# A change to a kernel

A Trainium2 kernel in raw Bass. Each change is traced through the code before it is run; then its result is given, and at the end why.

## The inputs

From the reference program:

~~~python
kernel_name = 'mk_metaformer_d4_conv_nhwc256_r4_f9f41d'
~~~

The reference program's inputs, by name, type and shape:

~~~text
x: float32 [2, 16, 16, 64]
L0_conv_in_proj_w: float32 [64, 256]
L0_conv_conv_w: float32 [128, 128, 3, 3]
L0_conv_conv_b: float32 [128]
L0_conv_xproj_w: float32 [192, 128]
L0_conv_dt_w: float32 [4, 128, 16]
L0_conv_dt_b: float32 [4, 128]
L0_conv_A_logs: float32 [4, 128, 16]
L0_conv_Ds: float32 [4, 128]
L0_conv_out_proj_w: float32 [128, 64]
L0_ffn_Wr: float32 [64, 8]
L0_ffn_br: float32 [8]
L0_ffn_ln_g: float32 [8, 64]
L0_ffn_ln_b: float32 [8, 64]
L0_ffn_W1: float32 [8, 64, 256]
L0_ffn_b1: float32 [8, 256]
L0_ffn_W2: float32 [8, 256, 64]
L0_ffn_b2: float32 [8, 64]
L1_conv_qkv_w: float32 [192, 64]
L1_conv_qkv_b: float32 [192]
L1_conv_proj_w: float32 [64, 64]
L1_conv_proj_b: float32 [64]
L1_conv_rpb: float32 [8, 13, 13]
L1_ffn_Wg: float32 [64, 8]
L1_ffn_bg: float32 [8]
L1_ffn_W1: float32 [8, 64, 256]
L1_ffn_b1: float32 [8, 256]
L1_ffn_W2: float32 [8, 256, 64]
L1_ffn_b2: float32 [8, 64]
L2_conv_W1: float32 [64, 16]
L2_conv_b1: float32 [16]
L2_conv_W2: float32 [16, 36]
L2_conv_b2: float32 [36]
L2_ffn_gate_w: float32 [64, 8]
L2_ffn_gate_b: float32 [8]
L2_ffn_w1: float32 [8, 64, 256]
L2_ffn_b1: float32 [8, 256]
L2_ffn_w2: float32 [8, 256, 64]
L2_ffn_b2: float32 [8, 64]
L3_conv_W: float32 [64, 64]
L3_ffn_gate_w: float32 [64, 16]
L3_ffn_gate_b: float32 [16]
L3_ffn_w1: float32 [16, 64, 128]
L3_ffn_w2: float32 [16, 64, 128]
L3_ffn_w3: float32 [16, 128, 64]
~~~

## The kernel

This version passes the check below. Parts that the changes do not touch are left out, as marked.

~~~python
from contextlib import ExitStack
import concourse.bass as bass
from concourse import mybir
import numpy as np
ALU = mybir.AluOpType
ACT = mybir.ActivationFunctionType
F32 = mybir.dt.float32
BF16 = mybir.dt.bfloat16
X_AXIS = mybir.AxisListType.X
P = 128
BATCH, SIDE, CH = 2, 16, 64
TOKENS = BATCH * SIDE * SIDE
TB = TOKENS // P
HALVES = P // CH
# ... lines 15 to 17 left out
INNER, STATE, RANK, DIRS = 128, 16, 16, 4
# ... lines 19 to 21 left out
SEQ = SIDE * SIDE
PARTS = 3
PAIRS_PER_DIR = GROUPS * PER_GROUP // 2
PAIRS = DIRS * PAIRS_PER_DIR
# ... lines 26 to 29 left out
KEYS = KEY_ROWS * SIDE
KEY_HALF = KEYS // 2
# ... lines 32 to 35 left out
TAP_BLOCKS = [(0, 1), (4, 5), (6, 7), (3, 2), (8,)]
CAPACITY = 80
E_OF = [8, 8, 8, 16]
# ... lines 39 to 45 stand in the diff
LOG_C2, LOG_C1, LOG_C0 = 0.32755528, -1.5263569653, 3.0529197377
def build(nc, d, out):
    ctx = ExitStack()
    with ctx:
        def sb(name, shape, dt=F32):
            return ctx.enter_context(nc.sbuf_tensor(name, shape, dt))
        def sem(name):
            return ctx.enter_context(nc.semaphore(name))
        ps = ctx.enter_context(nc.psum_tensor("ps", [P, 8, BANK], F32))
        def bank(i):
            return ps[:, i, :]
        def decay_banks(i):
            return ps[:, 2 * (i % 2):2 * (i % 2) + 2, :]
        def gate_bank(j):
            return 5 if j == 2 else 1 + 2 * (j % 2)
        def turn_bank(n, image):
            return bank((0, 5 if n % 2 else 1)[image])
# ... lines 63 to 83 left out
        def col(name, i=0):
            o = COLS_AT[name][0] + i
            return cols[:, o:o + 1]
# ... lines 87 to 89 left out
        def row(name):
            o, n = ROWS_AT[name]
            return rows[:, o:o + n]
        x = sb("x", [P, 9, TB, CH])
        xn = sb("xn", [P, TB, HALVES * CH])
        xt = sb("xt", [P, TOKENS])
        stats = sb("stats", [P, TB, 6])
        mv = sb("mv", [P, TB, 2])
# ... lines 98 to 103 stand in the diff
        aneg = sb("aneg", [P, 64])
        w_out = sb("w_out", [P, CH])
        idle = sb("idle", [P, 512], BF16)
# ... lines 107 to 118 left out
        def view(at, n):
            return arena[:, at:at + n]
# ... lines 121 to 129 left out
        w_xdt = view(28544, DIRS * P)[0:RANK].rearrange("p (k c) -> p k c", k=DIRS)
        w_dt = view(29056, DIRS * P)[0:RANK].rearrange("p (k c) -> p k c", k=DIRS)
        w_fdt = view(29568, DIRS * P).rearrange("p (k c) -> p k c", k=DIRS)
        d_mix = view(30080, 2 * P).rearrange("p (k c) -> p k c", k=2)
        alog = view(30592, P)[0:64]
# ... lines 135 to 155 stand in the diff
        sm = view(5120, 16 * KEYS).rearrange("p (r k) -> p r k", r=16)
        pr = view(7936, 16 * KEYS).rearrange("p (r k) -> p r k", r=16)
        pt = view(23688, 4 * 512)[0:KEY_HALF].rearrange("p (r l) -> p r l", r=4)
        vz = view(26248, 2048)[0:KEY_HALF].rearrange("p (u h c) -> p u h c", u=8, h=HEADS)
        at = view(28296, 1024).rearrange("p (a l) -> p a l", a=2)
# ... lines 161 to 163 left out
        lg = sb("lg", [P, 64]); dl = sb("dl", [P, 64]); c1 = sb("c1", [P, 64]); oh1 = sb("oh1", [P, 64])
# ... lines 165 to 174 left out
        load = {n: sem("l_" + n) for n in LOADS}
        dve_step, pool_step = sem("dve_step"), sem("pool_step")
        var_ready, rstd_ready, ln_ready = sem("var_ready"), sem("rstd_ready"), sem("ln_ready")
        xt_padded, w_i2_padded = sem("xt_padded"), sem("w_i2_padded")
        xt_ps, xt_sb, resid = sem("xt_ps"), [sem("xt_sb_act"), sem("xt_sb_dve")], sem("resid")
        zeroed = sem("zeroed")
        zmax_ready, square_ready, log_at_ready = sem("zmax_ready"), sem("square_ready"), sem("log_at_ready")
        half_c1_set = sem("half_c1_set")
        prep_ps, fdt_ps, aexp_ready, aneg_ready = sem("prep_ps"), sem("fdt_ps"), sem("aexp_ready"), sem("aneg_ready")
        fdt_sb, bias_seen, w1_scaled = sem("fdt_sb"), sem("bias_seen"), sem("w1_scaled")
        xi_ps, z_ps, xp_ready, conv_ps, u0_ready = sem("xi_ps"), sem("z_ps"), sem("xp_ready"), sem("conv_ps"), sem("u0_ready")
        zs_ready = sem("zs_ready")
# ... lines 187 to 194 stand in the diff
        bc_ps, bc_sb, diag_ready = sem("bc_ps"), sem("bc_sb"), sem("diag_ready")
        first_cols_zero = sem("first_cols_zero")
        rest0_ready = [sem("delta_rest"), sem("delta_u_rest")]
        dspread, uspread, exp_done = sem("dspread"), sem("uspread"), sem("exp_done")
        mul_done, scan_done, hc_done, sum_done = sem("mul_done"), sem("scan_done"), sem("hc_done"), sem("sum_done")
        gated_ready, proj_ps = sem("gated_ready"), sem("proj_ps")
        logits, gap, gap_act, w_ready, wt_ps, wt_sb = (sem(n) for n in ("logits", "gap", "gap_act", "w_ready", "wt_ps", "wt_sb"))
        hid_ps, hid_ready, y_ready, wb_ps, wb_sb, comb = (sem(n) for n in ("hid_ps", "hid_ready", "y_ready", "wb_ps", "wb_sb", "comb"))
        acc_ready, out_ps, gate_ready = sem("acc_ready"), sem("out_ps"), sem("gate_ready")
        oh_ready, count_ps = sem("oh_ready"), sem("count_ps")
        bias_ready = sem("bias_ready")
        qk_ps, v_ps, q_sb, k_sb, v_sb = (sem(n) for n in ("qk_ps", "v_ps", "q_sb", "k_sb", "v_sb"))
        score, masked, negmax, prob, pt_ps, pt_sb, pv = (sem(n) for n in ("score", "masked", "negmax", "prob", "pt_ps", "pt_sb", "pv"))
        inverse, normed, apr_ps = (sem(n) for n in ("inverse", "normed", "apr_ps"))
        at_sb = [sem("at_sb_dve"), sem("at_sb_act")]
        ih_ps, ih_sb, pad_ready, wq_ps, prod_ready, inv_ps = (sem(n) for n in ("ih_ps", "ih_sb", "pad_ready", "wq_ps", "prod_ready", "inv_ps"))
        stored = sem("stored")
        block = ctx.enter_context(nc.Block())
        def high(v2d):
            return v2d.bitcast(BF16).rearrange("p (l two) -> p l two", two=2)[:, :, 1]
        def tiles(v, n=TB):
            return v.rearrange("p (t e) -> p t e", t=n)
        def spread_last(v, n):
            return v.unsqueeze(2).to_broadcast([v.shape[0], v.shape[1], n])
        def probs_copy(eng, h, g):
# ... lines 220 to 222 left out
            src, dst = bank(5 + g)[0:KEY_HALF], pt[:, 2 * (h % 2) + g]
            if g == 0:
                eng.activation(dst, src, ACT.Copy).then_inc(pt_sb[0], 1)
            else:
                eng.tensor_copy(dst, src).then_inc(pt_sb[1], 1)
        pt_sb = [sem("pt_sb_act"), sem("pt_sb_dve")]
        qz_ready = [sem("qz_ready_dve"), sem("qz_ready_act")]
# ... lines 230 to 233 left out
        def delta_u(eng, k):
# ... lines 235 to 238 left out
            eng.tensor_tensor(dd[:, k, 1], dd[:, k, 0], u[:, k], ALU.mult).then_inc(u_made(k)[0], 1)
        def u_made(k):
            return delta_u_ready[k // 2], k % 2 + 1
        def lost(eng, k):
            eng.wait_ge(z1_ready, k + 1)
            eng.tensor_tensor(z1[k], zmax[:, k], z1[k], ALU.subtract).then_inc(lost_ready, 1)
        def log1p(eng, k):
# ... lines 246 to 248 left out
            eng.tensor_tensor(z1[k], z1[k], dd[:, k, 1], ALU.add).then_inc(log1p_ready[on], 1)
        def part(eng, k, r):
# ... lines 251 to 257 left out
            src = (dd[:, k] if r == 0 else res[:, k % 2, 0]).rearrange("p v l -> p (v l)")
# ... lines 259 to 262 left out
        def _(sp):
            def get(name, dst, src):
                sp.dma_start(dst, src).then_inc(load[name], 16)
# ... lines 266 to 269 left out
            get("alog", alog, d["alog"])
            get("w_xdt", w_xdt, d["w_xdt"])
            get("w_dt", w_dt, d["w_dt"])
            get("w_conv", w_conv, d["w_conv"])
# ... lines 274 to 280 stand in the diff
            get("w2_0", w2[0], d["w2_0"])
            get("rpb", bias[:], d["rpb"])
            get("w_qk", w_qk[:], d["w_qk"])
            get("w_v", w_v[:], d["w_v"])
            get("w_pr", w_pr[:], d["w_pr"])
            get("w_i1", w_i1[:], d["w_i1"])
# ... lines 287 to 300 stand in the diff
        @block.gpsimd
        def _(pool):
            def rsqrt(n):
                w = 2 if n == 1 else 1
                pool.wait_ge(var_ready, n + 1)
                pool.tensor_tensor(rstd[:, 0:w], ve[:, 0:w], mhalf[:, 0:w], ALU.pow).then_inc(rstd_ready, 1)
            pool.memset(mhalf[:], -0.5).then_inc(pool_step, 1)
            pool.memset(idle[:], 0.0).then_inc(pool_step, 1)
            pool.memset(xt[:], 0.0).then_inc(xt_padded, 1)
            pool.memset(xp, 0.0).then_inc(zeroed, 1)
            pool.memset(log_from[:], LOG_FROM).then_inc(zeroed, 1)
            pool.memset(half_c1[:], LOG_C1 / 2).then_inc(half_c1_set, 1)
# ... lines 313 to 319 stand in the diff
                if i == 0:
                    pool.wait_ge(bc_sb, 2)
                elif i % PAIRS_PER_DIR == 0:
                    pool.wait_ge(bc_sb, 2 * k + 2)
                if i >= HC_SLOTS:
                    pool.wait_ge(sum_done, (i - HC_SLOTS) // 2 + 1)
                pool.wait_ge(scan_done, i + 1)
                c_all = bc[:, k, 1].unsqueeze(1).to_broadcast([P, 2, 2 * SEQ])
                pool.tensor_tensor(hc[:, i % HC_SLOTS], states[i % 4], c_all, ALU.mult).then_inc(hc_done, 1)
# ... lines 329 to 333 left out
                    delta_u(pool, {9: 2, 13: 3}[i])
                if i in (4, 10, 18):
# ... lines 336 to 371 stand in the diff
                        w = pr[:, TB * (h % 4):TB * (h % 4) + TB]
                        pool.tensor_tensor(w, w, spread_last(rrec[:, TB * h:TB * h + TB], KEYS), ALU.mult).then_inc(normed, 1)
        @block.scalar
        def _(act):
            act.wait_ge(xt_padded, 1)
            def turned(n):
# ... lines 378 to 387 stand in the diff
            act.activation(zs, bank(2), ACT.Silu).then_inc(zs_ready, 1)
            act.wait_ge(load["cols"], 16)
            act.wait_ge(conv_ps, 1)
            act.activation(u[:, 0], bank(3), ACT.Silu, bias=col("conv_b")).then_inc(u0_ready, 1)
            act.preload_act_table_set("natural_log_exp_and_others")
            act.wait_ge(zeroed, 2)
            act.activation(log_at[:], log_from[:], ACT.Ln, bias=1.0).then_inc(log_at_ready, 1)
            def bc_copy(q):
# ... lines 396 to 398 left out
                act.activation(bc[:, q // 2, q % 2], bank(7), ACT.Copy).then_inc(bc_sb, 1)
            def log_of(k):
                act.wait_ge(zmax_ready, k + 1)
                act.activation(dd[:, k, 1], zmax[:, k], ACT.Ln, bias=1.0).then_inc(log_ready, 1)
            def square(k):
                act.wait_ge(zmin_ready, k + 1)
                act.activation(z_[k], zmin[k], ACT.Square, bias=half_c1[:]).then_inc(square_ready, 1)
            for k in range(DIRS):
                act.wait_ge(dts_ps, k + 1)
                act.activation(dd[:, k, 1], bank(k), ACT.Abs, bias=col("dt_b", k)).then_inc(abs_ready, 1)
                act.wait_ge(abs_ready, k + 1)
                act.activation(z_[k], dd[:, k, 1], ACT.Exp, scale=-1.0).then_inc(z_ready, 1)
                act.activation(dd[:, k, 0], bank(k), ACT.Relu, bias=col("dt_b", k)).then_inc(relu_ready, 1)
                if k == 0:
                    log_of(0)
                if k == 2:
                    act.wait_ge(rev_ps, 1)
                    act.activation(u[:, 1], bank(5), ACT.Copy).then_inc(u_back_ready, 1)
                if k == 1:
# ... lines 418 to 421 left out
                    act.activation(aneg[:], aexp[:], ACT.Copy, scale=-1.0).then_inc(aneg_ready, 1)
            bc_copy(1)
            act.wait_ge(half_c1_set, 1)
            for i in range(PAIRS):
# ... lines 426 to 428 left out
                for s, (g, m) in enumerate(pair_tiles[i]):
# ... lines 430 to 432 left out
                    act.activation(a, a, ACT.Exp, scale=aneg[:, q:q + 1]).then_inc(exp_done, 1)
                if i == 0:
                    act.activation(grid(u[:, 3]), columns_first(u[:, 1]), ACT.Copy).then_inc(u_back_ready, 1)
                if i in (1, 4, 5):
                    log_of({1: 1, 4: 2, 5: 3}[i])
# ... lines 438 to 447 stand in the diff
                    act.wait_ge(hid_ps, base + j + 1)
                    if j >= RING:
                        act.wait_ge(y_ready, base_w + (j - RING) // 4 + 1)
                    p, q = divmod(j, 4)
# ... lines 452 to 477 stand in the diff
            act.wait_ge(b1f_ready, 1)
            experts(0, ACT.Gelu)
# ... lines 480 to 482 left out
            act.activation(qf, bank(1), ACT.Identity, bias=col("q_b")).then_inc(q_sb, 1)
            act.wait_ge(q_sb, 1)
            for h in range(1, HEADS, 2):
                act.activation(qz[:, h], qf, ACT.Copy, scale=head_mask[:, h:h + 1]).then_inc(qz_ready[1], 1)
# ... lines 487 to 497 left out
            act.activation(at[:, 1], bank(7), ACT.Copy).then_inc(at_sb[1], 1)
            act.preload_act_table(ACT.Gelu)
            turned(3)
# ... lines 501 to 507 stand in the diff
                           xt[0:CH].rearrange("p (b h w) -> p b h w", b=2, h=SIDE), ACT.Copy).then_inc(pad_ready, 1)
# ... lines 509 to 519 stand in the diff
            for j in range(16):
                act.wait_ge(hid_ps, 48 + j + 1)
                if j >= 2:
                    act.wait_ge(hid_ready, 48 + j - 1)
                act.activation(gate[:, j % 2], bank(gate_bank(j)), ACT.Silu).then_inc(gate_ready, 1)
                if j == 2:
                    act.wait_ge(gap, 4)
                    act.activation(th[:], m2[:], ACT.Tanh, scale=-0.5).then_inc(gap_act, 1)
# ... lines 528 to 532 left out
        def _(pe):
# ... lines 534 to 546 left out
            def turned(n):
                for side in range(2):
                    pe.wait_ge(xt_sb[side], n + 1)
            def got(*names):
                for n in names:
                    pe.wait_ge(load[n], 16)
# ... lines 553 to 563 left out
            pe.matmul(bank(1), w_in[:, 0:INNER], xt[:], start=True, stop=True).then_inc(xi_ps, 1)
            pe.matmul(bank(2), w_in[:, INNER:], xt[:], start=True, stop=True).then_inc(z_ps, 1)
# ... lines 566 to 588 left out
            dts(3)
            pe.wait_ge(diag_ready, 1)
# ... lines 591 to 603 stand in the diff
            def in_parts(i, v, part):
                k = i // PAIRS_PER_DIR
                whole = dd[:, k, v] if part == 0 else res[:, k % 2, part - 1, v]
                return high(whole)
            def spread_part(i, v, part):
                done = []
                for s, (g, m) in enumerate(pair_tiles[i]):
                    rows_ = slice(32 * g, 32 * g + 32)
                    src = in_parts(i, v, part)[rows_]
                    if v == 0:
                        src = src.rearrange("p (b l) -> p b l", b=2)[:, :, 1:SEQ]
# ... lines 615 to 624 left out
            def split_known(i, v):
                k, first = divmod(i, PAIRS_PER_DIR)
# ... lines 627 to 645 left out
            def sum_states(q):
                for i in (2 * q, 2 * q + 1):
                    if i < PAIRS - HC_ON_DVE:
                        pe.wait_ge(hc_done, i + 1)
                    else:
                        pe.wait_ge(hc_last, i + 1 - (PAIRS - HC_ON_DVE))
# ... lines 652 to 654 left out
                last.then_inc(sum_done, 1)
# ... lines 656 to 658 left out
            pe.wait_ge(first_cols_zero, 1)
# ... lines 660 to 675 left out
            pe.wait_ge(mul_done, PAIRS)
# ... lines 677 to 682 left out
            last.then_inc(proj_ps, 1)
            def experts(f):
# ... lines 685 to 695 stand in the diff
                    last = pe.matmul(bank(7)[:, t * e_n:(t + 1) * e_n], xt[:, t * P:(t + 1) * P], wr[f][:], start=True, stop=True)
                last.then_inc(logits, 1)
# ... lines 698 to 741 stand in the diff
                        if between and q == per // 2:
                            weights(p)
                        j = per * p + q
                        blk = 4 * p + 2 * (q % 2) + q // 2 if f < 3 else j
                        pe.wait_ge(hid_ready, base + j + 1)
                        o = CH * (q % 2)
                        last = pe.matmul(ps[o:o + CH, 5 + p % 2, :], w2[f][:, blk], hid[:, j % RING],
                                         start=(q < 2), stop=(q >= per - 2), skip_group_check=True)
                    last.then_inc(y_ready, 1)
                def weights_turn():
                    pe.wait_ge(w_ready, f + 1)
                    for t in range(TB):
                        last = pe.transpose(bank(7).bitcast(BF16)[0:PARTS * e_n, t * P:(t + 1) * P],
                                            wp[:, t, 0:PARTS * e_n], ident16)
# ... lines 756 to 761 stand in the diff
                    pe.matmul(bank(7), spread_w[e_n][0:PARTS * e_n, p], wt[0:PARTS * e_n, :], start=True, stop=True).then_inc(wb_ps, 1)
                hidden(0)
                if f == 2:
                    pe.wait_ge(oh_ready, 1)
                    for t in range(TB):
                        for t2 in range(t + 1):
# ... lines 768 to 783 stand in the diff
                              start=(t == 0), stop=False, skip_group_check=True)
                pe.wait_ge(comb, base_w + pairs)
                for t in range(TB):
                    last = pe.matmul(bank(0)[:, t * CH:(t + 1) * CH], tmp[:, (pairs - 1) % 2, t * P:(t + 1) * P], stack_i,
# ... lines 788 to 793 left out
            for a in range(2):
                pe.matmul(bank(1 + a), w_qk[:, a], xt[:], start=True, stop=True).then_inc(qk_ps, 1)
# ... lines 796 to 879 left out
        def _(dve):
# ... lines 881 to 886 left out
            def link(ins):
                mark(ins)
                settle()
            def norm(n):
                src = x[:, n]
# ... lines 892 to 901 left out
                if n == 1:
                    link(dve.tensor_scalar(ve[:, 0], mv[:, :, 1], EPS[n], None, ALU.add))
                    link(dve.reciprocal(sq[:], ve[:, 0]))
                    link(dve.tensor_tensor(sq[:], sq[:], mv[:, :, 1], ALU.mult))
                    dve.tensor_scalar(ve[:, 1], sq[:], EPS[1], None, ALU.add).then_inc(var_ready, 1)
                else:
# ... lines 908 to 923 stand in the diff
            norm(0)
            dve.wait_ge(zeroed, 1)
# ... lines 926 to 941 left out
            def bounded(k):
                dve.wait_ge(z_ready, k + 1)
                dve.tensor_scalar(zmax[:, k], z_[k], LOG_FROM, None, ALU.max).then_inc(zmax_ready, 1)
                dve.tensor_scalar(zmin[k], z_[k], LOG_FROM, None, ALU.min).then_inc(zmin_ready, 1)
                dve.wait_ge(zmax_ready, k + 1)
                dve.tensor_scalar(z1[k], zmax[:, k], 1.0, -1.0, ALU.add, ALU.add).then_inc(z1_ready, 1)
# ... lines 948 to 958 left out
            def delta(k):
# ... lines 960 to 964 left out
                dve.scalar_tensor_tensor(out=dd[:, k, 0], in0=z_[k], scalar=LOG_C2, in1=z1[k],
                                         op0=ALU.mult, op1=ALU.add).then_inc(delta_ready, 1)
# ... lines 967 to 972 left out
            def first_rests(v):
                for r in range(2):
                    if r:
                        dve.wait_ge(rest0_ready[v], 1)
                    src = dd[:, 0, v] if r == 0 else res[:, 0, 0, v]
                    dve.tensor_tensor(res[:, 0, r, v], src, high(src), ALU.subtract).then_inc(rest0_ready[v], 1)
# ... lines 979 to 983 left out
            def times_b(i):
# ... lines 985 to 990 left out
                dve.tensor_tensor(states[i % 4], ps[:, 4:6, :], b_all, ALU.mult).then_inc(mul_done, 1)
            times_b(0)
            for i in range(PAIRS):
# ... lines 994 to 999 left out
                dve.tensor_tensor_scan(h, decay_banks(i).rearrange("p s l -> p (s l)"), h,
                                       0.0, ALU.mult, ALU.add).then_inc(scan_done, 1)
# ... lines 1002 to 1010 left out
            for i in range(PAIRS - HC_ON_DVE, PAIRS):
                dve.wait_ge(scan_done, i + 1)
                dve.wait_ge(sum_done, (i - HC_SLOTS) // 2 + 1)
                dve.tensor_tensor(hc[:, i % HC_SLOTS], states[i % 4], c_all, ALU.mult).then_inc(hc_last, 1)
            dve.wait_ge(bias_seen, 1)
            dve.tensor_tensor(b1f[:], bank(7)[:, 0:16], colv("b1_0"), ALU.add).then_inc(b1f_ready, 1)
            dve.wait_ge(sum_done, PAIRS // 2)
            dve.wait_ge(zs_ready, 1)
            dve.tensor_tensor(gated, bank(6), zs, ALU.mult).then_inc(gated_ready, 1)
            def add(n, src, sem_, count):
                dve.wait_ge(sem_, count)
# ... lines 1022 to 1033 stand in the diff
                        gate_mul(j)
            def router(f):
                e_n = E_OF[f]
# ... lines 1037 to 1043 stand in the diff
                                              op0=ALU.is_ge, op1=ALU.mult))
                link(dve.tensor_reduce(i1[:], tiles(c1[:, 0:n]), X_AXIS, ALU.max))
                gate_muls(f, 0, 1)
# ... lines 1047 to 1059 left out
                else:
                    link(dve.scalar_tensor_tensor(out=d2[:, 0:n], in0=oh1[:, 0:n], scalar=-BIG, in1=dl[:, 0:n],
                                                  op0=ALU.mult, op1=ALU.add))
                    dve.tensor_reduce(m2[:], tiles(d2[:, 0:n]), X_AXIS, ALU.max).then_inc(gap, 1)
# ... lines 1064 to 1080 left out
                dve.tensor_tensor(wp[:, :, 2 * e_n:3 * e_n], r3, wp[:, :, e_n:2 * e_n], ALU.subtract).then_inc(w_ready, 1)
                dve.wait_ge(wt_ps, f + 1)
                dve.tensor_copy(wt[0:PARTS * e_n, :], bank(7).bitcast(BF16)[0:PARTS * e_n, 0:TOKENS]).then_inc(wt_sb, 1)
            def combine(f, p):
                base_w, pairs = 4 * f, E_OF[f] // 2
                dve.wait_ge(wb_sb, base_w + p + 1)
                dve.wait_ge(y_ready, base_w + p + 1)
                o = acc if p == 0 else tmp[:, p % 2]
                b2 = col(f"b2_{f}", p) if f < 3 else 0.0
                dve.scalar_tensor_tensor(out=o, in0=bank(5 + p % 2), scalar=b2, in1=wb[:, p],
                                         op0=ALU.add, op1=ALU.mult).then_inc(comb, 1)
                if 0 < p < pairs - 1:
                    dve.wait_ge(comb, base_w + p + 1)
# ... lines 1094 to 1098 left out
            def finish(f):
# ... lines 1100 to 1110 left out
                dve.tensor_tensor(x[:, n + 1], x[:, n], nan_a.rearrange("p (t c) -> p t c", t=TB), ALU.add).then_inc(resid, 1)
# ... lines 1112 to 1118 left out
            dve.tensor_scalar(kf, bank(2), col("k_b"), None, ALU.add).then_inc(k_sb, 1)
            dve.wait_ge(q_sb, 1)
            for h in range(0, HEADS, 2):
# ... lines 1122 to 1128 stand in the diff
            xb = nan_a.rearrange("p (t c) -> p t c", t=TB)
            mark(dve.tensor_tensor(xb, x[:, 2], pr_b, ALU.add))
            dve.wait_ge(bias_ready, 2)
# ... lines 1132 to 1134 left out
            for h in range(HEADS):
                for t in range(TB):
# ... lines 1137 to 1141 left out
                    dve.tensor_tensor_reduce(sm[:, unit % 16], bank(1 + (unit // 2) % 4)[:, o:o + KEYS], bias[:, t % 2, h],
                                             1.0, -3.0e38, ALU.add, ALU.max, mx[:, unit:unit + 1]).then_inc(masked, 1)
# ... lines 1144 to 1153 left out
            probs_copy(dve, HEADS - 2, 1)
            probs_copy(dve, HEADS - 1, 1)
            dve.wait_ge(apr_ps, 1)
# ... lines 1157 to 1163 stand in the diff
            finish(1)
# ... lines 1165 to 1171 stand in the diff
            for r, taps in enumerate(TAP_BLOCKS):
                dve.wait_ge(wq_ps, r + 1)
                whole = len(taps) == 2 and taps[1] == taps[0] + 1
                for half, tap in enumerate(taps[:1] if whole else taps):
                    dy, dx = divmod(tap, 3)
                    rows_ = slice(0, P) if whole else slice(CH * half, CH * half + CH)
                    dx -= half
                    last = dve.tensor_tensor(grid(prod[rows_, r]), grid(bank(2 + r)[rows_]),
                                             xpp[rows_, :, dy:dy + SIDE, dx:dx + SIDE], ALU.mult)
# ... lines 1181 to 1187 stand in the diff
            finish(2)
# ... lines 1189 to 1195 stand in the diff
                    dve.wait_ge(y_ready, 12 + (j - RING) // 2 + 1)
                dve.tensor_tensor(hid[:, j % RING], gate[:, j % 2], bank(gate_bank(j) + 1), ALU.mult).then_inc(hid_ready, 1)
# ... lines 1198 to 1205 left out
    at, o = {}, 0
    for n, s in sizes:
        at[n] = (o, s)
# ... lines 1209 to 1211 left out
                            ("tap_sum", 5 * CH), ("window", 2 * KEYS), ("head_mask", HEADS), ("rank8", TB * 8), ("rank16", TB * 16)])
C16_AT, C16_COLS = _places([("ident", P), ("tri", P), ("ones", P), ("spread", PER_GROUP * P),
# ... lines 1214 to 1220 stand in the diff
ARENA = 27136 + (HC_SLOTS + 2) * 1024
def scan_order():
    return np.arange(INNER)
# ... lines 1224 to 1226 left out
        for half, tap in enumerate(taps):
# ... lines 1228 to 1260 left out
        for part in range(P // 32):
# ... lines 1262 to 1264 left out
    for e_n in (8, 16):
# ... lines 1266 to 1271 left out
def lay_out(a):
# ... lines 1273 to 1281 left out
    half = xproj.shape[0] // 2
    o["w_xdt"] = np.stack([xproj[half * (k // 2) + RANK * (k % 2):][:RANK] for k in range(DIRS)], 1)
    o["w_dt"] = a["L0_conv_dt_w"].transpose(2, 0, 1)
    o["w_bc"] = np.stack([np.stack([np.tile(xproj[half * (k // 2) + 2 * RANK + 2 * STATE * v + STATE * (k % 2):][:STATE].T, (1, TILE_CH))
                                    for v in range(2)], 1) for k in range(DIRS)], 1)
# ... lines 1287 to 1296 stand in the diff
    i, key = np.arange(P)[:, None], np.arange(KEYS)
    o["rpb"] = np.zeros((P, 2, HEADS, KEYS), np.float32)
# ... lines 1299 to 1303 left out
        token, at = np.nonzero(near)
# ... lines 1305 to 1314 left out
    of = np.where(rows < 0, 0, rows // (TAPS * CH // INV_GROUPS) * TAPS + rows % TAPS)
# ... lines 1316 to 1320 left out
    c["ds"][:] = a["L0_conv_Ds"].T
    c["ds"][:, 1::2] = c["ds"][::-1, 1::2]
    for f, n in enumerate(("L0_ffn_b1", "L1_ffn_b1", "L2_ffn_b1")):
        c[f"b1_{f}"][:] = a[n].reshape(16, P).T
# ... lines 1325 to 1332 stand in the diff
    return {n: np.ascontiguousarray(v) for n, v in o.items()}
def kernel(**inputs):
# ... lines 1335 to 1344 left out
~~~

## The check

Each version is built for the chip and then run in the instruction-level simulator with its race detector on. The run must end, and the outputs must be finite and agree with the reference within bounds. A version can fail by a data race, a semaphore race, a deadlock, NaN or inf, wrong values, a read of memory that it has not written, or a refusal by the build. The simulator fills memory that was never written with NaN and refuses most reads of bytes that still belong to an earlier tile. The race detector takes semaphore waits and drains, with what follows from them, as order. Queue order serves between TensorE's matmuls and transposes, except in the row-tile case below; on another engine it does not order a compute instruction's write after an earlier compute instruction's read, whatever the distance. It also counts as data races, when nothing orders them, two engines on one PSUM bank and 32-partition quadrant, reads included; two matmuls from different row tiles of one tiling mode into one bank and quadrant; and two Pool instructions in which different Q7 cores both read or both write the same 16 partitions, the cores being counted from each operand's start partition. A wait on an engine's compute instruction covers its earlier compute instructions. Most reads of SBUF or PSUM bytes last written under another tensor's name are refused, padding included.

## Change 1, to the kernel above

~~~diff
--- before.py
+++ after.py
@@ -39,7 +39,6 @@
 LN_OF_FFN = [1, 3, 5, 7]
 EPS = [1e-6, 1e-5, 1e-6, 1e-5, 1e-6, 1e-5, 1e-6, 1e-5]
 RING = 8
-W1_CHUNKS = [(1, 0), (2, 0), (3, 0), (3, 2048)]
 HC_ON_DVE = 1
 WARM_NORM = [0, 23, 17, 13, 17, 17, 23, 17]
 LOG_FROM = 2.0 ** -6
@@ -98,6 +97,7 @@
         ve = sb("ve", [P, 2, TB])
         rstd = sb("rstd", [P, 2, TB])
         sq = sb("sq", [P, TB])
+        unscale = sb("unscale", [P, TB])
         mhalf = sb("mhalf", [P, 2, TB])
         w_bc = sb("w_bc", [P, DIRS, 2, P])
         aexp = sb("aexp", [P, 64])
@@ -135,21 +135,15 @@
         hc = view(27136, HC_SLOTS * 1024).rearrange("p (b s l) -> p b s l", b=HC_SLOTS, s=2)
         z_ = [view(25088, 512)] + [sb(f"z_{k}", [P, 512])[:] for k in range(1, DIRS)]
         z1 = [view(30720, 512)] + [sb(f"z1_{k}", [P, 512])[:] for k in range(1, DIRS)]
-        zmax = view(14848, 2048).rearrange("p (k l) -> p k l", k=DIRS)
-        zmin = [view(16896, 512)] + [xn.rearrange("p t c -> p (t c)"), xt[:], sb("zmin_3", [P, 512])[:]]
+        zmax = view(15360, 2048).rearrange("p (k l) -> p k l", k=DIRS)
+        zmin = [view(17408, 512)] + [xn.rearrange("p t c -> p (t c)"), xt[:], sb("zmin_3", [P, 512])[:]]
         gated = view(2560, 512)
         hid = view(0, RING * 512).rearrange("p (r l) -> p r l", r=RING)
         wb = view(4096, 4096).rearrange("p (q l) -> p q l", q=8)
         acc = view(8192, 512)
         tmp = view(8704, 1024).rearrange("p (r l) -> p r l", r=2)
         gate = view(9728, 1024).rearrange("p (r l) -> p r l", r=2)
-        w1 = sb("w1_0", [P, 16 * P])[:]
-        w1_parts = {1: [view(o, 1024).bitcast(BF16) for o in (11264, 12288)],
-                    2: [view(o, 1024).bitcast(BF16) for o in (13312, 14336)],
-                    3: [view(o, 2048).bitcast(BF16) for o in (15360, 17408)]}
-        stage = view(29320, 2048)
-        x_rest = view(31368, 512)
-        x_last = view(31880, 512)
+        w1 = [sb("w1_0", [P, 8 * P])[:], view(11264, 1024), view(12288, 1024), view(13312, 2048)]
         w2 = [sb("w2_0", [P, 16, CH])[:]] + [view(19456 + 1024 * f, 1024).rearrange("p (b c) -> p b c", c=CH) for f in range(3)]
         qf, kf = view(0, 512), view(512, 512)
         qz = view(1024, 4096).rearrange("p (h l) -> p h l", h=HEADS)
@@ -187,8 +181,6 @@
         rev_ps, u_ready, dts_ps, delta_ready = sem("rev_ps"), sem("u_ready"), sem("dts_ps"), sem("delta_ready")
         delta_u_ready, rest_ready = [sem("delta_u_dve"), sem("delta_u_pool")], sem("rest_ready")
         abs_ready, z_ready, log_ready, z1_ready = sem("abs_ready"), sem("z_ready"), sem("log_ready"), sem("z1_ready")
-        w_staged, w_rest, w_split = sem("w_staged"), sem("w_rest"), sem("w_split")
-        x_rest_ready, x_last_ready, x_twice = sem("x_rest_ready"), sem("x_last_ready"), sem("x_twice")
         zmin_ready, u_back_ready = sem("zmin_ready"), sem("u_back_ready")
         b1f_ready, hc_last = sem("b1f_ready"), sem("hc_last")
         lost_ready, log1p_ready, relu_ready = sem("lost_ready"), [sem("log1p_dve"), sem("log1p_pool")], sem("relu_ready")
@@ -274,7 +266,7 @@
             get("w_bc", w_bc[:], d["w_bc"])
             get("c16", c16[:], d["c16"])
             get("rows", rows[:], d["rows"].partition_broadcast(P))
-            get("w1_0", w1[CH:P, :], d["w1_0"])
+            get("w1_0", w1[0], d["w1_0"])
             get("w_out", w_out[:], d["w_out"])
             for f in range(4):
                 get(f"wr_{f}", wr[f][:], d[f"wr_{f}"])
@@ -287,14 +279,11 @@
             sp.wait_ge(w_i2_padded, 1)
             get("w_i2", w_i2[0:INV_HID + 1], d["w_i2"])
             get("w_pt", w_pt[:], d["w_pt"])
+            for f in range(1, 4):
+                get(f"w1_{f}", w1[f], d[f"w1_{f}"])
             sp.wait_ge(sum_done, PAIRS // 2)
-            for c, (f, first) in enumerate(W1_CHUNKS):
-                if c:
-                    sp.wait_ge(w_split, 2 * c)
-                for half in range(2):
-                    sp.dma_start(stage[CH * half:CH * half + CH], d[f"w1_{f}"][:, first:first + 2048]).then_inc(w_staged, 16)
-                if f > c:
-                    get(f"w2_{f}", w2[f], d[f"w2_{f}"])
+            for f in range(1, 4):
+                get(f"w2_{f}", w2[f], d[f"w2_{f}"])
             sp.wait_ge(resid, 8)
             sp.dma_start(out.rearrange("(t p) c -> p t c", p=P), x[:, 8]).then_inc(stored, 16)
             sp.wait_ge(stored, 16)
@@ -313,7 +302,6 @@
             pool.wait_ge(pool_step, 1)
             rsqrt(0)
             pool.memset(w_i2[:], 0.0).then_inc(w_i2_padded, 1)
-            pool.memset(w1[0:CH, :], 0.0).then_inc(zeroed, 1)
             lost(pool, 0)
             for i in range(PAIRS - HC_ON_DVE):
                 k = i // PAIRS_PER_DIR
@@ -336,36 +324,22 @@
                     part(pool, {4: 1, 10: 2, 18: 3}[i], 0)
                 if i in (5, 11, 19):
                     part(pool, {5: 1, 11: 2, 19: 3}[i], 1)
-            def weight_rest(c, step):
-                if step == 0:
-                    pool.wait_ge(w_staged, 32 * (c + 1))
-                else:
-                    pool.wait_ge(w_split, 2 * c + 1)
-                w = stage[CH:P]
-                pool.tensor_tensor(w, w, high(w), ALU.subtract).then_inc(w_rest, 1)
-                pool.wait_ge(w_rest, 2 * c + step + 1)
-            rsqrt(1)
-            pool.wait_ge(rstd_ready, 2)
-            weight_rest(0, 0)
+            pool.wait_ge(hc_last, HC_ON_DVE)
             pool.wait_ge(load["rpb"], 16)
             pool.wait_ge(load["c32"], 16)
             for q in range(2):
                 outside = window[:, q].unsqueeze(1).to_broadcast([P, HEADS, KEYS])
                 pool.tensor_tensor(bias[:, q], bias[:, q], outside, ALU.add).then_inc(bias_ready, 1)
+            rsqrt(1)
+            pool.wait_ge(sum_done, PAIRS // 2)
             pool.wait_ge(bias_ready, 2)
-            weight_rest(0, 1)
-            pool.wait_ge(sum_done, PAIRS // 2)
             pool.memset(view(22528, 2 * PAD * PAD), 0.0).then_inc(zeroed, 1)
             pool.memset(ih, 1.0).then_inc(zeroed, 1)
+            pool.wait_ge(zeroed, 4)
+            pool.memset(view(26248, 2048)[0:KEY_HALF], 0.0).then_inc(zeroed, 1)
             pool.wait_ge(zeroed, 5)
-            pool.memset(view(26248, 2048)[0:KEY_HALF], 0.0).then_inc(zeroed, 1)
-            pool.wait_ge(zeroed, 6)
             for n in range(2, 8):
                 rsqrt(n)
-                if 3 <= n <= 5:
-                    pool.wait_ge(rstd_ready, n + 1)
-                    weight_rest(n - 2, 0)
-                    weight_rest(n - 2, 1)
                 if n == 2:
                     for h in range(HEADS):
                         pool.wait_ge(inverse, h + 1)
@@ -378,10 +352,6 @@
                 m = P if n % 2 else CH
                 act.wait_ge(xt_ps, 2 * n + 1)
                 act.activation(xt[0:m, 0:SEQ], turn_bank(n, 0)[0:m, 0:SEQ], ACT.Copy).then_inc(xt_sb[0], 1)
-                if n in (3, 5, 7):
-                    act.activation(x_last[CH:P, 0:SEQ], turn_bank(n, 0)[CH:P, 0:SEQ], ACT.Copy).then_inc(x_twice, 1)
-                    act.wait_ge(xt_sb[1], n + 1)
-                    act.activation(x_last[CH:P, SEQ:], turn_bank(n, 1)[CH:P, 0:SEQ], ACT.Copy).then_inc(x_twice, 1)
             act.preload_act_table(ACT.Silu)
             turned(0)
             act.wait_ge(z_ps, 1)
@@ -438,10 +408,6 @@
                     square({1: 1, 4: 2, 5: 3}[i])
                 if k < DIRS - 1 and ii in (3, 5):
                     bc_copy(2 * (k + 1) + (ii == 5))
-            def weight_split(c, step):
-                f, first = W1_CHUNKS[c]
-                act.wait_ge(w_rest, 2 * c + step + 1)
-                act.activation(w1_parts[f][step][:, first:first + 2048], high(stage), ACT.Copy).then_inc(w_split, 1)
             def experts(f, func):
                 base, base_w = 16 * f, 4 * f
                 for j in range(16):
@@ -452,26 +418,23 @@
                     blk = 4 * p + 2 * (q % 2) + q // 2
                     b1 = b1f[:, blk:blk + 1] if f == 0 else col(f"b1_{f}", blk)
                     act.activation(hid[:, j % RING], bank(1 + j % 4), func, bias=b1).then_inc(hid_ready, 1)
-                    if f < 2 and j in (4, 12):
-                        weight_split(f, j // 12)
-                    if f == 2 and j == 6:
-                        weight_split(3, 0)
                     if f == 2 and j == 1:
                         act.wait_ge(gap, f + 1)
                         act.activation(ex[:, 0:32], dl[:, 0:32], ACT.Exp).then_inc(gap_act, 1)
                     if j == 2 and f < 2:
                         act.wait_ge(gap, f + 1)
                         act.activation(th[:], m2[:], ACT.Tanh, scale=-0.5).then_inc(gap_act, 1)
-                    if j % 4 == 3 and j > 3:
-                        weight_copy(base_w, p - 1)
+                    if j in (11, 13):
+                        weight_copy(base_w, (j - 11) // 2)
+                weight_copy(base_w, 2)
                 weight_copy(base_w, 3)
             def weight_copy(base_w, p):
                 act.wait_ge(wb_ps, base_w + p + 1)
                 act.activation(wb[:, p], bank(7), ACT.Copy).then_inc(wb_sb, 1)
             act.wait_ge(bias_seen, 1)
-            for e in range(8):
-                o = w1[CH:P, 2 * e * P:(2 * e + 2) * P]
-                last = act.activation(o, o, ACT.Copy, scale=col("ln_g", e)[CH:P])
+            for p in range(4):
+                o = w1[0][:, 2 * p * P:(2 * p + 2) * P]
+                last = act.activation(o, o, ACT.Copy, scale=col("ln_g", p))
             last.then_inc(w1_scaled, 1)
             act.preload_act_table(ACT.Gelu)
             turned(1)
@@ -501,7 +464,7 @@
             experts(1, ACT.Gelu)
             act.preload_act_table(ACT.Exp)
             turned(4)
-            act.wait_ge(zeroed, 5)
+            act.wait_ge(zeroed, 4)
             act.wait_ge(xt_sb[0], 5)
             act.wait_ge(xt_sb[1], 5)
             act.activation(xpp[0:CH, :, 1:SIDE + 1, 1:SIDE + 1],
@@ -509,11 +472,8 @@
             act.wait_ge(ih_ps, 1)
             act.activation(ih[0:INV_HID], bank(1)[0:INV_HID], ACT.Identity,
                            bias=col("b_i1")[0:INV_HID]).then_inc(ih_sb, 1)
-            weight_split(2, 0)
-            weight_split(2, 1)
             turned(5)
             experts(2, ACT.Relu)
-            weight_split(3, 1)
             act.preload_act_table(ACT.Silu)
             turned(6)
             turned(7)
@@ -591,13 +551,18 @@
             for a in range(2):
                 pe.matmul(bank(6), d_mix[:, a], u[:, 2 * a], start=(a == 0), stop=False, skip_group_check=True)
             bc_mm(1)
+            def w1_block(f, blk):
+                p, q = divmod(blk, 4)
+                half, o = (q // 2, (2 * p + q % 2) * P) if f < 3 else (blk // 16, blk % 16 * P)
+                return w1[f][CH * half:CH * half + CH, o:o + P]
             def bias_blocks(n):
                 if n == 0:
                     got("w1_0", "cols")
-                    pe.wait_ge(zeroed, 3)
                     pe.wait_ge(bc_sb, 2 * DIRS)
-                for blk in range(4 * n, 4 * n + 4):
-                    last = pe.matmul(bank(7)[:, blk:blk + 1], w1[:, blk * P:(blk + 1) * P], col("ln_b", blk // 2),
+                for q in range(4):
+                    half = q % 2
+                    blk = 4 * n + 2 * half + q // 2
+                    last = pe.matmul(bank(7)[:, blk:blk + 1], w1_block(0, blk), col("ln_b", n)[CH * half:CH * half + CH],
                                      start=True, stop=True)
                 if n == 3:
                     last.then_inc(bias_seen, 1)
@@ -685,11 +650,7 @@
                 n, e_n = LN_OF_FFN[f], E_OF[f]
                 pairs = e_n // 2
                 base, base_w = 16 * f, 4 * f
-                got(f"wr_{f}", f"w2_{f}")
-                if f == 0:
-                    got("w1_0")
-                else:
-                    pe.wait_ge(w_split, (0, 2, 4, 8)[f])
+                got(f"wr_{f}", f"w2_{f}", f"w1_{f}")
                 turn(n)
                 turned(n)
                 for t in range(TB):
@@ -698,44 +659,22 @@
                 if f == 0:
                     pe.wait_ge(w1_scaled, 1)
                 per = 16 // pairs
-                def products(wanted):
-                    for part in range(PARTS):
-                        if part == 1:
-                            pe.wait_ge(x_rest_ready, f)
-                        if part == 2:
-                            pe.wait_ge(x_last_ready, f)
-                            pe.wait_ge(x_twice, 2 * f)
-                        for b, blk in wanted:
-                            last = pe.matmul(bank(b), w1_parts[f][part // 2][:, blk * P:(blk + 1) * P],
-                                             high((xt[:], x_rest, x_last)[part]), start=(part == 0), stop=(part == PARTS - 1),
-                                             skip_group_check=True)
-                            if part == PARTS - 1 and (f < 3 or blk >= 16):
-                                last.then_inc(hid_ps, 1)
                 def hidden(p):
-                    if f and p == 0:
-                        if f < 3:
-                            products([(1 + q, 2 * (q % 2) + q // 2) for q in range(4)])
-                        else:
-                            products([(1 + 2 * j + h, 16 * h + j) for j in range(2) for h in range(2)])
-                        return
-                    for q in range(per):
+                    for q in range(0, per, 2 if f < 3 else 1):
                         j = per * p + q
                         if f < 3:
                             if j >= 4:
-                                pe.wait_ge(hid_ready, base + j - 3)
-                            blk = 4 * p + 2 * (q % 2) + q // 2
-                            if f:
-                                products([(1 + j % 4, blk)])
-                            else:
-                                pe.matmul(bank(1 + j % 4), w1[:, blk * P:(blk + 1) * P], xt[:], start=True, stop=True)\
-                                  .then_inc(hid_ps, 1)
+                                pe.wait_ge(hid_ready, base + j - 2)
+                            blk = 4 * p + q // 2
+                            pe.matmul(bank(1 + j % 4), w1_block(f, blk), xt[0:CH], start=True, stop=True).then_inc(hid_ps, 1)
+                            pe.matmul(bank(2 + j % 4), w1_block(f, blk + 2), xt[CH:P], start=True, stop=True).then_inc(hid_ps, 1)
                         else:
                             if j > 2:
                                 pe.wait_ge(hid_ready, base + j - 1)
-                            products([(gate_bank(j), j), (gate_bank(j) + 1, 16 + j)])
+                            pe.matmul(bank(gate_bank(j)), w1_block(f, j), xt[0:CH], start=True, stop=True)
+                            pe.matmul(bank(gate_bank(j) + 1), w1_block(f, 16 + j), xt[CH:P], start=True, stop=True)\
+                              .then_inc(hid_ps, 1)
                 def down(p, between=False):
-                    if p == 0:
-                        weights_turn()
                     if p >= 2:
                         pe.wait_ge(comb, base_w + p - 1)
                     for q in range(per):
@@ -756,6 +695,7 @@
                     last.then_inc(wt_ps, 1)
                 def weights(p):
                     if p == 0:
+                        weights_turn()
                         pe.wait_ge(wt_sb, f + 1)
                     else:
                         pe.wait_ge(wb_sb, base_w + p)
@@ -768,16 +708,27 @@
                             last = pe.matmul(bank(0)[:, t * 8:t * 8 + 8], tri16 if t2 == t else ones16,
                                              oh16[:, t2 * 8:t2 * 8 + 8], start=(t2 == 0), stop=(t2 == t))
                     last.then_inc(count_ps, 1)
-                lag = 0 if f < 3 else 1
-                for p in range(1, pairs):
-                    hidden(p)
-                    if p - 1 - lag >= 0:
-                        down(p - 1 - lag)
-                        weights(p - 1 - lag)
-                for p in range(pairs - 1 - lag, pairs):
-                    down(p, between=(p == pairs - 1))
-                    if p < pairs - 1:
-                        weights(p)
+                if f < 3:
+                    hidden(1)
+                    down(0)
+                    hidden(2)
+                    down(1)
+                    weights(0)
+                    hidden(3)
+                    weights(1)
+                    down(2)
+                    weights(2)
+                    down(3, between=True)
+                else:
+                    for p in range(1, pairs):
+                        hidden(p)
+                        if p >= 2:
+                            down(p - 2)
+                            weights(p - 2)
+                    for p in range(pairs - 2, pairs):
+                        down(p, between=(p == pairs - 1))
+                        if p < pairs - 1:
+                            weights(p)
                 pe.wait_ge(acc_ready, f + 1)
                 for t in range(TB):
                     pe.matmul(bank(0)[:, t * CH:(t + 1) * CH], acc[:, t * P:(t + 1) * P], stack_i,
@@ -908,16 +859,15 @@
                     dve.tensor_scalar(ve[:, 0], mv[:, :, 1], EPS[n], None, ALU.add).then_inc(var_ready, 1)
                 dve.wait_ge(rstd_ready, n + 1)
                 if n == 1:
-                    link(dve.tensor_tensor(rstd[:, 1], rstd[:, 0], rstd[:, 1], ALU.mult))
+                    link(dve.tensor_tensor(rstd[:, 0], rstd[:, 0], rstd[:, 1], ALU.mult))
                 for t in range(TB):
-                    w = 2 if n in (3, 5, 7) else 1
+                    w = 2 if n % 2 else 1
                     last = dve.tensor_scalar(xn[:, t, 0:w * CH].rearrange("p (w c) -> p w c", c=CH),
                                              src[:, t].unsqueeze(1).to_broadcast([P, w, CH]),
                                              mv[:, t, 0:1], rstd[:, 0, t:t + 1], ALU.subtract, ALU.mult)
-                    if n == 1:
-                        last = dve.tensor_scalar(xn[:, t, CH:P], src[:, t], mv[:, t, 0:1], rstd[:, 1, t:t + 1],
-                                                 ALU.subtract, ALU.mult)
                     last.then_inc(ln_ready, 1)
+                if n == 1:
+                    link(dve.tensor_tensor(unscale[:], ve[:, 1], rstd[:, 1], ALU.mult))
                 m = P if n % 2 else CH
                 dve.wait_ge(xt_ps, 2 * n + 2)
                 dve.tensor_copy(xt[0:m, SEQ:], turn_bank(n, 1)[0:m, 0:SEQ]).then_inc(xt_sb[1], 1)
@@ -1022,12 +972,6 @@
                 dve.tensor_tensor(x[:, n + 1], x[:, n], src.rearrange("p (t c) -> p t c", t=TB), ALU.add)\
                    .then_inc(resid, 1)
             add(0, bank(1)[:, 0:TB * CH], proj_ps, 1)
-            def split_input(f):
-                dve.wait_ge(xt_sb[0], LN_OF_FFN[f] + 1)
-                dve.wait_ge(xt_sb[1], LN_OF_FFN[f] + 1)
-                dve.tensor_tensor(x_rest, xt[:], high(xt[:]), ALU.subtract).then_inc(x_rest_ready, 1)
-                dve.wait_ge(x_rest_ready, f)
-                dve.tensor_tensor(x_last[0:CH], x_rest[0:CH], high(x_rest[0:CH]), ALU.subtract).then_inc(x_last_ready, 1)
             def gate_muls(f, *blocks):
                 if f == 3:
                     for j in blocks:
@@ -1037,7 +981,11 @@
                 n = TB * e_n
                 dve.wait_ge(load["rows"], 16)
                 dve.wait_ge(logits, f + 1)
-                link(dve.tensor_tensor(lg[:, 0:n], bank(7)[:, 0:n], row(f"br_{f}"), ALU.add))
+                if f == 0:
+                    link(dve.tensor_tensor(tiles(lg[:, 0:n]), tiles(bank(7)[:, 0:n]), spread_last(unscale[:], e_n), ALU.mult))
+                    link(dve.tensor_tensor(lg[:, 0:n], lg[:, 0:n], row(f"br_{f}"), ALU.add))
+                else:
+                    link(dve.tensor_tensor(lg[:, 0:n], bank(7)[:, 0:n], row(f"br_{f}"), ALU.add))
                 link(dve.tensor_reduce(m1[:], tiles(lg[:, 0:n]), X_AXIS, ALU.max))
                 link(dve.tensor_tensor(tiles(dl[:, 0:n]), tiles(lg[:, 0:n]), spread_last(m1[:], e_n), ALU.subtract))
                 link(dve.scalar_tensor_tensor(out=c1[:, 0:n], in0=dl[:, 0:n], scalar=0.0, in1=rank_of[e_n],
@@ -1122,7 +1070,7 @@
                 dve.tensor_scalar(qz[:, h], qf, head_mask[:, h:h + 1], None, ALU.mult).then_inc(qz_ready[0], 1)
             dve.wait_ge(v_ps, 1)
             v_b = row("v_b")[0:KEY_HALF].unsqueeze(1).to_broadcast([KEY_HALF, 8, CH])
-            dve.wait_ge(zeroed, 6)
+            dve.wait_ge(zeroed, 5)
             dve.tensor_tensor(vz[:, :, :, 0:HEAD_CH], bank(5)[0:KEY_HALF].rearrange("p (u h c) -> p u h c", u=8, h=HEADS),
                               v_b.rearrange("p u (h c) -> p u h c", h=HEADS), ALU.add).then_inc(v_sb, 1)
             pr_b = row("pr_b").unsqueeze(1).to_broadcast([P, TB, CH])
@@ -1157,7 +1105,6 @@
             settle()
             dve.tensor_tensor(x[:, 3], xb, bank(1)[:, 0:256].rearrange("p (t c) -> p t c", t=TB), ALU.add).then_inc(resid, 1)
             norm(3)
-            split_input(1)
             router(1)
             for p in range(4):
                 combine(1, p)
@@ -1165,7 +1112,7 @@
             norm(4)
             dve.wait_ge(xt_sb[0], 5)
             dve.wait_ge(xt_sb[1], 5)
-            dve.wait_ge(zeroed, 5)
+            dve.wait_ge(zeroed, 4)
             dve.tensor_copy(xpp[CH:P, :, 1:SIDE + 1, 0:SIDE],
                             xt[0:CH].rearrange("p (b h w) -> p b h w", b=2, h=SIDE)).then_inc(pad_ready, 1)
             dve.wait_ge(pad_ready, 2)
@@ -1181,7 +1128,6 @@
                 last.then_inc(prod_ready, 1)
             add(4, bank(7)[:, 0:256], inv_ps, 1)
             norm(5)
-            split_input(2)
             router(2)
             for p in range(4):
                 combine(2, p)
@@ -1189,7 +1135,6 @@
             norm(6)
             add(6, bank(1)[:, 0:256], proj_ps, 2)
             norm(7)
-            split_input(3)
             def gate_mul(j):
                 dve.wait_ge(gate_ready, j + 1)
                 if j >= RING:
@@ -1214,7 +1159,7 @@
                             ("spread_w8", 4 * P), ("spread_w16", 8 * P)])
 COLS_AT, COLS_N = _places([("conv_b", 1), ("dt_b", 4), ("ds", 4), ("b1_0", 16), ("b1_1", 16), ("b1_2", 16),
                            ("b2_0", 4), ("b2_1", 4), ("b2_2", 4), ("q_b", 1), ("k_b", 1), ("b_i1", 1),
-                           ("ln_g", 8), ("ln_b", 8)])
+                           ("ln_g", 4), ("ln_b", 4)])
 ROWS_AT, ROWS_N = _places([("br_0", 32), ("br_1", 32), ("br_2", 32), ("br_3", 64), ("v_b", CH), ("pr_b", CH)])
 LOADS = ["x", "c32", "c16", "cols", "rows", "w_in", "alog", "w_xdt", "w_dt", "w_conv", "w_bc", "w_out", "rpb",
          "w_qk", "w_v", "w_pr", "w_i1", "w_i2", "w_pt"] + [f"{a}_{f}" for a in ("w1", "w2", "wr") for f in range(4)]
@@ -1287,10 +1232,10 @@
     o["alog"] = a["L0_conv_A_logs"][:, scan_order()].reshape(64, P)
     o["w_out"] = a["L0_conv_out_proj_w"][scan_order()]
     for f, n in enumerate(("L0_ffn_W1", "L1_ffn_W1", "L2_ffn_w1")):
-        o[f"w1_{f}"] = a[n].transpose(1, 0, 2).reshape(CH, -1)
+        o[f"w1_{f}"] = np.concatenate([a[n][half::2].transpose(1, 0, 2).reshape(CH, -1) for half in range(2)], 0)
         w = a[n[:-2] + ("W2" if f < 2 else "w2")]
         o[f"w2_{f}"] = w.reshape(16, P, CH).transpose(1, 0, 2)
-    o["w1_3"] = np.concatenate([a["L3_ffn_" + n].transpose(1, 0, 2).reshape(CH, -1) for n in ("w1", "w2")], 1)
+    o["w1_3"] = np.concatenate([a["L3_ffn_" + n].transpose(1, 0, 2).reshape(CH, -1) for n in ("w1", "w2")], 0)
     o["w2_3"] = a["L3_ffn_w3"].transpose(1, 0, 2)
     for f, n in enumerate(("L0_ffn_Wr", "L1_ffn_Wg", "L2_ffn_gate_w", "L3_ffn_gate_w")):
         o[f"wr_{f}"] = rows_to(a[n])
@@ -1325,8 +1270,8 @@
         c[f"b2_{f}"][:] = a[n[:-1] + "2"].reshape(4, P).T
     c["q_b"][:, 0], c["k_b"][:, 0] = np.tile(qkv_b[0:CH], 2), np.tile(qkv_b[CH:2 * CH], 2)
     c["b_i1"][:INV_HID, 0] = a["L2_conv_b1"]
-    c["ln_g"][CH:] = a["L0_ffn_ln_g"].T
-    c["ln_b"][CH:] = a["L0_ffn_ln_b"].T
+    for n in ("ln_g", "ln_b"):
+        c[n][:] = a["L0_ffn_" + n].reshape(4, P).T
     o["cols"] = np.concatenate(list(c.values()), 1)
     r = [np.tile(a[n], TB) for n in ("L0_ffn_br", "L1_ffn_bg", "L2_ffn_gate_b", "L3_ffn_gate_b")]
     o["rows"] = np.concatenate([*r, qkv_b[2 * CH:], a["L1_conv_proj_b"]])
~~~

### Trace

1. Hunks in order.
 - `W1_CHUNKS` goes; `unscale` [P, TB] is added.
 - `zmax` moves to arena 15360–17408 and `zmin[0]` to 17408–17920. `w1` becomes a list: own tensor [P, 1024], then views 11264, 12288 and 13312–15360. `w1_parts`, `stage`, `x_rest`, `x_last` go.
 - Semaphores `w_staged`, `w_rest`, `w_split`, `x_rest_ready`, `x_last_ready`, `x_twice` go.
 - SP: `w1_0` fills 128 partitions; `w1_1..3` load before the `sum_done` wait, `w2_1..3` after it.
 - Pool: the `w1` memset and `weight_rest` go, `rsqrt(1)` moves, and `zeroed` ends at 5 instead of 6.
 - ACT: `weight_split` and the `x_last` copies go; weight copies move to j = 11, 13 and after the loop; scaling covers 4 column pairs.
 - PE: `w1_block`, `bias_blocks`, `hidden` and the f < 3 order change to K = 64 fp32 matmuls.
 - DVE: double normalisation for n = 1, then `unscale` on the logits; `split_input` goes.
 - Host: `w1_*`, `ln_g`, `ln_b` are laid out in two partition halves.

2. Space and shapes. `w1_0` shrinks from 8192 to 4096 bytes a partition, and `unscale` adds 4·TB = 16, so the total falls. Each w1 view ends where the next begins, and the last ends at 15360, where the moved `zmax` starts. For f < 3 the host array is [128, 8·128] = [128, 1024]; for f = 3 it is [128, 2048]. Both match. Any other arena users of 11264–15360 during the scan would be in left-out lines, so the early loads cannot be tested against them.

3. Do the `zeroed` waits still count? The increments are `xp` 1, `log_from` 2, pad 3, `ih` 4, `vz` 5. Pool waits 4 before the vz memset, ACT and the padding copy wait 4, and the vz writer waits 5. Dropping the wait for 3 in `bias_blocks` goes with the removed memset, because `got("w1_0", "cols")` now covers all 128 partitions. The counts agree.

4. Pool order. `pool.wait_ge(hc_last, HC_ON_DVE)` waits for 1, and DVE reaches that increment without `bias` or `rstd` n = 1. `rsqrt(1)` then needs `var_ready` 2 from DVE's norm(1), which follows `proj_ps`; PE needs neither `bias_ready` nor rstd for that in the printed lines. No cycle shows.

5. Arithmetic for n = 1. `rstd[:,0]` becomes the product of both reciprocals, and xn holds the twice-normalised rows in both halves. `unscale = ve[:,1] * rstd[:,1]` is the square root of the second variance, which returns the logits to the single normalisation before `br_0` is added. `link` settles `rstd[:,0]`, `unscale` and the logits before their readers. `ln_g` and `ln_b` reshape(4, P).T puts expert 2p in partitions 0–63 and 2p+1 in 64–127, as does `a[n][half::2]`. For block 4p+q, `w1_block` gives half q//2 and column (2p + q%2)·128: expert 2p+half, block q%2. The layout agrees.

6. Does the new order for f < 3 deadlock?
 - `hidden` j = 4 waits base+2, which frees banks 1 and 2; j = 6 waits base+4, which frees 3 and 4.
 - ACT reaches j = 11 after `hidden(2)` and `down(0)`, then waits `wb_ps` base_w+1, given by `weights(0)` before `hidden(3)`.
 - `hidden(3)` needs hid_ready base+10 and base+12, both incremented before that copy blocks.
 - After j = 13 the copy waits `wb_ps` +2: `weights(1)` needs only `wb_sb` +1.
 - `weights(2)` needs `wb_sb` +2, and the final `weights(3)` needs +3 from the copy after the loop. ACT can finish j = 15 with `y_ready` base_w+2.
 No cycle. For f = 3, `weights_turn` now runs with `weights(0)` after `down(0)`, as it did in effect before.

7. Banks in `hidden`. With `xt[0:CH]` and `xt[CH:P]` the operands start at partitions 0 and 64, so two row tiles of the 64-row mode are in play. For f < 3 and j = 0, 2, 4, tile 0 writes banks 1, 3, 1 and tile 64 writes 2, 4, 2. For f = 3 tile 0 writes 1, 3, 5 and tile 64 writes 2, 4, 6. No bank is shared across the two tiles here.

8. Does `bias_blocks` keep the same separation? For n = 0, q = 0..3 gives half 0, 1, 0, 1 and blk 0, 2, 1, 3. `w1_block(0, 0)` is `w1[0][0:64, 0:128]`; `w1_block(0, 2)` is `w1[0][64:128, 0:128]`, since divmod(2, 4) gives q = 2, half 1. The moving operand `col("ln_b", n)[CH * half:CH * half + CH]` has the same start partition. So the first matmul is row tile 0 and the second row tile 64, both with M = 128.

9. Their outputs are `bank(7)[:, 0:1]` and `bank(7)[:, 2:3]`: one bank, all four quadrants. Between them stands no wait; the loop body is the matmul alone, and `then_inc(bias_seen, 1)` is on the last one, for n == 3. Disjoint columns do not help, because the clash is by bank and quadrant. The Trainium skill's PSUM page says different row tiles may not access one bank at the same time and that software must synchronise them; it measured silently wrong sums at 1–2 columns, the width here. Its TensorE page does say matmuls start and end in program order, but with different row groups running concurrently, so starts lie a few nanoseconds apart.

10. Could something close it? Before the change the operand was `w1[:, blk * P:(blk + 1) * P]` with K = 128, zero rows in 0–63, so there was a single row tile. That protection went with the memset. The check's exception takes queue order away across row tiles, and blocks 0/2, 2/1 and 1/3 each form such a pair in every call. This is certain on every schedule once the first `bias_blocks` call runs.

11. A second place, briefly: for f < 3 `hid_ps` is incremented by matmuls of both row tiles, and ACT waits base+1 for the first. Should the checker drop order across row tiles for increments too, that wait could be met by the other matmul. It comes later, in `experts(0)`, and is less certain.

12. Weighing. Layout, counts, space and the reordered waits hold as printed. The bank 7 bias matmuls meet the named row-tile conflict, and `bias_seen` shows they run before the first expert layer and so before the `hid_ps` question. The expected first failure is a data race on PSUM bank 7.

Verdict before the run: it fails with a data race (chance of passing: 13 in 100).

### Result

The version failed with a data race.

~~~text
PsumBankConflict: PSUM bank conflict (core 0): PE WRITE(ps) and the earlier PE WRITE(ps) both use PSUM bank 7, partitions 0-31, and nothing orders them: the earlier instruction is PE instruction #388 and engine PE is only synchronized with PE instructions through #371. PSUM collision: two Tensor Engine matmuls from different row tiles (stationary operands at SBUF partitions 0 and 64, tiling mode 64x128) write the same PSUM bank quadrant (partitions 0-127 and 0-127) without ordering. The PE array runs different row tiles of one tiling mode concurrently; on trn2 this is NRT error 1004 (PSUM_COLLISION) at 4 or more fp32 columns per matmul and silently wrong sums at 1-2 columns.
Prior Instruction I-1295 :  PE Matmult wait:S[bc_sb]>=8 out=[dt.float32@ps_set+3584:[[4096, 128], [1, 1]]] in=[dt.float32@cols_set+76:[[80, 64], [1, 1]], dt.float32@w1_0_set:[[1024, 64], [1, 128]]] start_tensor_calc=True stop_tensor_calc=True tile_size=(64, 128) tile_position=(0, 0) 
Current Instruction I-1296 :  PE Matmult out=[dt.float32@ps_set+3586:[[4096, 128], [1, 1]]] in=[dt.float32@cols_set+5196:[[80, 64], [1, 1]], dt.float32@w1_0_set+65536:[[1024, 64], [1, 128]]] start_tensor_calc=True stop_tensor_calc=True tile_size=(64, 128) tile_position=(64, 0) 
~~~

## Trying a fix

Steps 8 to 10 found this fault. I-1295 at `tile_position=(0, 0)` and I-1296 at (64, 0) are blocks 0 and 2 of `bias_blocks(0)`, both in bank 7. A zero-padded `ln_b` makes every bias matmul K = 128, hence one row tile, without padding `w1`; `hidden` separates its banks.

~~~diff
--- before.py
+++ after.py
@@ -563,5 +563,6 @@
                     half = q % 2
                     blk = 4 * n + 2 * half + q // 2
-                    last = pe.matmul(bank(7)[:, blk:blk + 1], w1_block(0, blk), col("ln_b", n)[CH * half:CH * half + CH],
+                    o = (2 * n + q // 2) * P
+                    last = pe.matmul(bank(7)[:, blk:blk + 1], w1[0][:, o:o + P], col("ln_b", 2 * n + half),
                                      start=True, stop=True)
                 if n == 3:
@@ -1160,5 +1161,5 @@
 COLS_AT, COLS_N = _places([("conv_b", 1), ("dt_b", 4), ("ds", 4), ("b1_0", 16), ("b1_1", 16), ("b1_2", 16),
                            ("b2_0", 4), ("b2_1", 4), ("b2_2", 4), ("q_b", 1), ("k_b", 1), ("b_i1", 1),
-                           ("ln_g", 4), ("ln_b", 4)])
+                           ("ln_g", 4), ("ln_b", 8)])
 ROWS_AT, ROWS_N = _places([("br_0", 32), ("br_1", 32), ("br_2", 32), ("br_3", 64), ("v_b", CH), ("pr_b", CH)])
 LOADS = ["x", "c32", "c16", "cols", "rows", "w_in", "alog", "w_xdt", "w_dt", "w_conv", "w_bc", "w_out", "rpb",
@@ -1271,6 +1272,8 @@
     c["q_b"][:, 0], c["k_b"][:, 0] = np.tile(qkv_b[0:CH], 2), np.tile(qkv_b[CH:2 * CH], 2)
     c["b_i1"][:INV_HID, 0] = a["L2_conv_b1"]
-    for n in ("ln_g", "ln_b"):
-        c[n][:] = a["L0_ffn_" + n].reshape(4, P).T
+    c["ln_g"][:] = a["L0_ffn_ln_g"].reshape(4, P).T
+    c["ln_b"][:] = np.repeat(a["L0_ffn_ln_b"].reshape(4, P).T, 2, 1)
+    c["ln_b"][CH:, 0::2] = 0.0
+    c["ln_b"][:CH, 1::2] = 0.0
     o["cols"] = np.concatenate(list(c.values()), 1)
     r = [np.tile(a[n], TB) for n in ("L0_ffn_br", "L1_ffn_bg", "L2_ffn_gate_b", "L3_ffn_gate_b")]
~~~

All sixteen bias matmuls now use one 128-row tile, so queue order serves in bank 7. The zeros in `ln_b` drop the other expert of the same `w1[0]` columns. `cols` grows from 80 to 84 columns, below its 88 before the change. What remains is a fault hidden behind the first: `hid_ps` counted across row tiles, or the early `w1_1..3` loads meeting an arena user in a left-out line. Neither looks likely enough to outweigh the cure. Chance of passing: 76 in 100.

The patched version passed the check.

The pass confirms that one row tile in bank 7 ends the conflict and that the padded `ln_b` keeps the values within bounds; the patched version was not run on a chip. The patch cures the fault without added waits. It gives up the K = 64 operands in the sixteen bias matmuls and four columns of the `cols` saving. The hunks work together, and none was tested alone.

## Why change 1 failed

Two matmuls from different row tiles of one tiling mode may not write one PSUM bank and quadrant at the same time, and software must order them: the message and the Trainium skill's PSUM page agree. Before the change, K = 128 over zero rows of `w1` kept every bias matmul in a single row tile, where queue order serves. A chip would be harmed as well: the PSUM page measured silently wrong sums at 1-2 columns, here the biases (not run).

The trace in hindsight. The forecast was right, by the true cause. Steps 8 and 9 decided it.

One false step: step 6 says `weights_turn` runs "after `down(0)`, as it did in effect before". Before, `down` called it under `if p == 0:` ahead of its own matmuls; now `weights(0)` calls it after them. No failure hangs on this.

Step 2 left any other arena users of 11264–15360 open because lines with arena views are left out. Step 11 doubted the `hid_ps` increments from both row tiles. The patched version keeps both and passes, so neither trips this check; for `hid_ps` the TensorE page also has matmuls completing in program order.

To carry over. When a change splits a K = 128 matmul into operands that start at partitions 0 and 64, list the PSUM bank and quadrants that each matmul writes, and compare more than neighbouring pairs. Where two row tiles of one tiling mode share a bank and quadrant, look for a semaphore wait or a drain that orders the two writes, since queue order and disjoint columns do not suffice.
